# A change to a kernel

A Trainium2 kernel in Tile. Each change is traced through the code before it is run; then its result is given, and at the end why.

## The inputs

The reference program's inputs, by name, type and shape:

~~~text
x: float32 [1, 128, 256]
ctx_768: float32 [1, 12544, 192]
L0_xattn_Wq: float32 [256, 256]
L0_xattn_bq: float32 [256]
L0_xattn_Wk: float32 [192, 256]
L0_xattn_bk: float32 [256]
L0_xattn_Wv: float32 [192, 256]
L0_xattn_bv: float32 [256]
L0_xattn_W1: float32 [256, 512]
L0_xattn_b1: float32 [512]
L0_xattn_W2: float32 [512, 256]
L0_xattn_b2: float32 [256]
L0_attn_c_attn_w: float32 [256, 768]
L0_attn_c_attn_b: float32 [768]
L0_attn_c_proj_w: float32 [256, 256]
L0_attn_c_proj_b: float32 [256]
L0_ffn_Wg: float32 [256, 8]
L0_ffn_bg: float32 [8]
L0_ffn_W1: float32 [8, 256, 1024]
L0_ffn_b1: float32 [8, 1024]
L0_ffn_W2: float32 [8, 1024, 256]
L0_ffn_b2: float32 [8, 256]
L1_xattn_Wq: float32 [256, 1024]
L1_xattn_Wk: float32 [192, 1024]
L1_xattn_Wv: float32 [192, 1024]
L1_xattn_Wo: float32 [1024, 256]
L1_xattn_bo: float32 [256]
L1_attn_W: float32 [256, 256]
L1_ffn_router_kernel_DE: float32 [256, 8]
L1_ffn_kernel_gating_EDF: float32 [8, 256, 512]
L1_ffn_kernel_up_EDF: float32 [8, 256, 512]
L1_ffn_kernel_down_EFD: float32 [8, 512, 256]
~~~

## The kernel

This version passes the check below. Parts that the changes do not touch are left out, as marked.

~~~python
from contextlib import ExitStack, contextmanager
import concourse.bass as bass
import concourse.tile as tile
from concourse import mybir
from concourse.masks import make_identity
from concourse._compat import with_exitstack
F32 = mybir.dt.float32
AF = mybir.ActivationFunctionType
ALU = mybir.AluOpType
AX = mybir.AxisListType
P = 128
D = 256
C = 192
SK = 12544
NH = 16
NE = 8
KB = 512
SB = 1024
# ... lines 19 to 25 left out
def perceiver(ctx: ExitStack, tc: tile.TileContext, a: dict, out: bass.AP):
    nc = tc.nc
    const = ctx.enter_context(tc.tile_pool(name="const", bufs=1))
    ring = ctx.enter_context(tc.tile_pool(name="ring", bufs=RING))
    xp = ctx.enter_context(tc.tile_pool(name="xp", bufs=2))
    small = ctx.enter_context(tc.tile_pool(name="small", bufs=4))
    banks = {}
    @contextmanager
    def psum_pool(name, w):
        with tc.tile_pool(name=name, bufs=2, space=bass.MemoryType.PSUM) as pool:
            banks["pool"], banks["w"] = pool, w
            yield pool
    def ps_s(name):
        return banks["pool"].tile([P, 2, KB], F32, tag="s", name=name)
    def ps_w(name):
        return banks["pool"].tile([P, KB], F32, tag="w", name=name, bufs=banks["w"])
    def slot(name):
        return ring.tile([P, 2 * KB], F32, tag="p", name=name)
    def slot_weight(name, ap):
        k, n = ap.shape
# ... lines 46 to 48 left out
    ps_wide, ps_t, ps_mm = ps_s, ps_w, ps_w
    def weight(pool, name, ap, tag=None):
        k, n = ap.shape
# ... lines 52 to 54 left out
    def context_weight(pool, name, ap):
        n = ap.shape[1]
        lo = pool.tile([P, n], F32, tag=name + "_lo", name=name + "_lo")
        hi = pool.tile([P, n], F32, tag=name + "_hi", name=name + "_hi")
        nc.sync.dma_start(lo, ap[0:P, :])
        nc.sync.dma_start(hi[0:64, :], ap[P:C, :])
        nc.sync.dma_start(hi[64:P, :], ap[P:C, :])
        return lo, hi
# ... lines 63 to 77 left out
    for u in range(2):
        nc.vector.tensor_reduce(
            parity[:, u : u + 1], headmask.rearrange("p (i u) -> p u i", u=2)[:, u, :], AX.X, ALU.add
# ... lines 81 to 94 left out
    def add_row(ps, off, n, start=False, rows=rows):
        nc.tensor.matmul(ps, ones[0:1, :], rows[0:1, off : off + n], start=start, stop=True)
# ... lines 97 to 99 left out
    def layernorm(x, name, bank=None):
# ... lines 101 to 106 left out
        if bank is None:
            table(AF.Exp, name + "_table")
# ... lines 109 to 112 left out
        return xn, transposed(xp, xn, 2, name + "T", tag="xnT", bank=bank)
    def transposed(pool, t, n, name, tag, bank=None, **kw):
        tT = pool.tile([P, n, P], F32, tag=tag, name=name, **kw)
        for g in range(0, n, 4):
            m = min(4, n - g)
            pt = ps_t(f"{name}_ps{g}") if bank is None else bank
# ... lines 119 to 122 left out
    def residual(x, ps, name):
        y = xp.tile([P, D], F32, tag="x", name=name)
        nc.vector.tensor_tensor(y, ps, x, ALU.add)
        return y
    def normalised(pool, acc, hd, name):
# ... lines 128 to 130 left out
        nc.vector.tensor_tensor(
            o, acc[:, :, 0:hd], rden.unsqueeze(2).to_broadcast([P, NH, hd]), ALU.mult
        )
        return o.rearrange("p h d -> p (h d)")
    NS = (SK + SB - 1) // SB
    def load_context(pool, name, s, bufs, queue=None, place=None):
        k0 = s * SB
        n = min(SB, SK - k0)
        h = n // 2
        if place is None:
            lo = pool.tile([P, SB], F32, tag="ctx_lo", name=name + "_lo", bufs=bufs)
            hi = pool.tile([P, SB // 2], F32, tag="ctx_hi", name=name + "_hi", bufs=bufs)
        else:
            lo, hi = place(name + "_lo"), place(name + "_hi")
        queue = queue or nc.sync
        queue.dma_start(lo[:, :n], a["ctxT"][0:P, k0 : k0 + n])
        for r in range(2):
            queue.dma_start(
# ... lines 149 to 166 stand in the diff
        def tiled():
            for kc in range(h // P):
                ks = slice(kc * P, (kc + 1) * P)
# ... lines 170 to 183 stand in the diff
        m = src.shape[1]
        for i in range(m):
            nc.tensor.transpose(pt[:, i * P : (i + 1) * P], src[:, i, :], ident)
        return pt[:, : m * P].rearrange("p (m q) -> p m q", q=P)
    def spread_column(dst, col):
        nc.tensor.transpose(dst, col.to_broadcast([P, P]), ident)
    def evacuated(i, dst, src):
        if i:
            nc.scalar.copy(dst, src)
        else:
            nc.vector.tensor_copy(dst, src)
    def router(logits, name, then=None):
        nmax = small.tile([P, 1], F32, tag="r_nmax", name=name + "_nmax")
        nc.vector.tensor_reduce(nmax, logits, AX.X, ALU.max, negate=True)
        pr = small.tile([P, NE], F32, tag="r_e", name=name + "_e")
        nc.scalar.activation(pr, logits, AF.Exp, bias=nmax)
        tot = small.tile([P, 1], F32, tag="r_tot", name=name + "_tot")
        nc.vector.tensor_reduce(tot, pr, AX.X, ALU.add)
        rtot = small.tile([P, 1], F32, tag="r_rtot", name=name + "_rtot")
        nc.vector.reciprocal(rtot, tot)
        if then is not None:
# ... lines 205 to 208 left out
        for i in range(2):
            m = small.tile([P, 1], F32, tag=f"r_m{i}", name=f"{name}_m{i}")
            nc.vector.tensor_reduce(m, prob, AX.X, ALU.max)
            at = small.tile([P, NE], F32, tag=f"r_at{i}", name=f"{name}_at{i}")
            nc.vector.scalar_tensor_tensor(at, prob, m, rank, ALU.is_equal, ALU.mult)
            first = small.tile([P, 1], F32, tag=f"r_first{i}", name=f"{name}_first{i}")
            nc.vector.tensor_reduce(first, at, AX.X, ALU.max)
            oh = small.tile([P, NE], F32, tag=f"r_oh{i}", name=f"{name}_oh{i}")
            nc.vector.tensor_scalar(oh, at, first, None, ALU.is_equal)
            best.append((m, oh))
            if i == 0:
                rest = small.tile([P, NE], F32, tag="r_rest", name=name + "_rest")
                nc.vector.scalar_tensor_tensor(rest, oh, -2.0, prob, ALU.mult, ALU.add)
                prob = rest
        return best
    def combined(best, ws, scale, name):
# ... lines 225 to 227 left out
        nc.vector.scalar_tensor_tensor(w2, best[1][1], ws[1], w, ALU.mult, ALU.add)
# ... lines 229 to 231 left out
    with tc.tile_pool(name="l0w", bufs=1) as lw:
# ... lines 233 to 238 left out
        with tc.tile_pool(name="l0x", bufs=1) as work, ExitStack() as ps0:
            pp = ps0.enter_context(psum_pool("ps0", 2))
            AHEAD, LAG = 4, 13
            NV = 5
            sbs = [(j, s) for j in range(2) for s in range(NS)]
            groups = [(m, g) for m, (j, s) in enumerate(sbs) for g in range(min(SB, SK - s * SB) // 256)]
            per_octet = len(groups) // 2
            first = [t % per_octet % 10 == 0 for t in range(len(groups))]
            last = [t + 1 == len(groups) or first[t + 1] for t in range(len(groups))]
            range_of, start_of = [], []
            for t in range(len(groups)):
                if first[t]:
                    start_of.append(t)
                range_of.append(len(start_of) - 1)
            last_of = [t for t in range(len(groups)) if last[t]]
            kTs, ps, mx, spreads, kept, os, deferred = {}, {}, {}, {}, {}, {}, {}
# ... lines 255 to 265 left out
            def queries(j, xnT, pq):
# ... lines 267 to 271 left out
                nc.vector.tensor_scalar(
                    qT, pq[:, :P], cols[:, COL_BQ + j : COL_BQ + j + 1], 0.25, ALU.add, ALU.mult
# ... lines 274 to 276 left out
            def bank_m(name):
                return pp.tile([P, KB], F32, tag="m", name=name, bufs=1)
            def bank_o(name):
                return pp.tile([P, KB], F32, tag="o", name=name, bufs=1)
# ... lines 281 to 284 left out
            def pieces(t):
# ... lines 286 to 289 left out
                if g == 0:
                    ctxs[m] = load_context(work, f"x0_ctx{m}", s, 2, None if m else nc.scalar)
                    kTs[m] = work.tile([P, SB], F32, tag="kT", name=f"x0_kT{m}", bufs=3)
                lo, hi, h = ctxs[m]
# ... lines 294 to 296 left out
                filling = t < LAG - 1 + AHEAD
                def keys_out(r, src):
                    dst = kTs[m][:, r * h : (r + 1) * h]
                    if filling:
                        nc.scalar.activation(dst, src[:, :h], AF.Identity, bias=bias)
                    else:
                        nc.vector.tensor_scalar(dst, src[:, :h], bias, None, ALU.add)
# ... lines 304 to 307 left out
                def first_half(kind, make, w, evacuate):
                    bank = spare if kind == "v" and m < 2 else None
                    unit = make(f"x0_{kind}{m}", w, ctxs[m], j, bank)
                    tiled, whole, out = work_of[kind]
                    tiled.append(unit[1])
                    whole.append(lambda: unit[2](0))
                    out.append(lambda: evacuate(0, unit[0][0]))
                    deferred[m, kind] = lambda: unit[2](1), lambda: evacuate(1, unit[0][1])
                def second_half(kind):
                    for part, f in zip(work_of[kind][1:], deferred.pop((m, kind))):
                        part.append(f)
                short = s == NS - 1
                if g == 0:
                    first_half("k", project_keys, xwk, keys_out)
                if g == 1 or short:
                    second_half("k")
                if g == 2 or short:
                    first_half("v", project_values, xwv, values_out)
# ... lines 326 to 328 left out
            def scores(t):
                m, g = groups[t]
                st = [ps_s(f"x0_s{t}_{k}") for k in range(2)]
                for c in range(2):
                    ks = slice((2 * g + c) * P, (2 * g + c + 1) * P)
                    for i in range(4):
                        rs = slice(32 * i, 32 * i + 32)
                        nc.tensor.matmul(
                            st[i // 2][:, i % 2, 256 * c : 256 * c + 256], kTs[m][rs, ks],
                            qz[rs, sbs[m][0]].rearrange("p u q -> p (u q)"), start=True, stop=True,
                        )
                return st
            def keep(t, st):
                b = range_of[t]
                ps[t] = [slot(f"x0_p{t}_{k}") for k in range(2)]
                if t == start_of[b] + 1:
                    mx[b] = work.tile([P, 2, 2, KB], F32, tag="mx", name=f"x0_mx{b}")
                for k in range(2):
                    nc.scalar.copy(ps[t][k], st[k].rearrange("p a n -> p (a n)"))
                    if first[t]:
                        continue
                    m = mx[b][:, 1 - k]
                    old = ps[t - 1][1 - k].rearrange("p (a n) -> p a n", a=2) if t == start_of[b] + 1 else m
                    if b:
                        nc.vector.tensor_tensor(m, st[1 - k], old, ALU.max)
                if b == 0 and not first[t]:
                    for k in range(2):
                        m = mx[b][:, k]
                        new, old = (ps[i][k].rearrange("p (a n) -> p a n", a=2) for i in (t, t - 1))
                        nc.vector.tensor_tensor(m, new, old if t == 1 else m, ALU.max)
            def fold(b):
                spreads[b] = work.tile([P, 4, 256], F32, tag="spread", name=f"x0_spread{b}", bufs=2)
                for k in (1, 0):
                    dst, m = spreads[b][:, 2 * k : 2 * k + 2], mx[b][:, k].rearrange("p a (c n) -> p a c n", c=2)
                    if last_of[b] - start_of[b] < 9:
                        nc.vector.tensor_reduce(dst, m.rearrange("p a c n -> p a n c"), AX.X, ALU.max)
                    else:
                        nc.vector.tensor_tensor(dst, m[:, :, 0], m[:, :, 1], ALU.max)
# ... lines 367 to 395 left out
            def shift(engine, t, k, banks, by):
                if banks.stop > banks.start:
                    v = ps[t][k].rearrange("p (a c n) -> p a c n", a=2, c=2)[:, banks]
                    n = banks.stop - banks.start
                    engine.tensor_tensor(v, v, by[:, banks].unsqueeze(2).to_broadcast([P, n, 2, 256]), ALU.add)
# ... lines 401 to 406 left out
            def exponent(t, k):
                nc.scalar.activation(ps[t][k], ps[t][k], AF.Exp)
            def attend(t):
                m, g = groups[t]
                b = range_of[t]
                if first[t]:
                    os[b] = bank_o(f"x0_o{b}")
                p = ps.pop(t)
                v = vs[m % NV]
                for c in range(2):
                    for u in range(2):
                        for i in range(4):
                            n0 = KB * (i % 2) + 256 * c + P * u
                            nc.tensor.matmul(
                                os[b][32 * i : 32 * i + 32, u * P : (u + 1) * P],
                                v[:, 2 * g + c, 17 * (2 * i + u) : 17 * (2 * i + u) + 32],
                                p[i // 2][:, n0 : n0 + P],
                                start=(first[t] and c == 0 and u == 0), stop=(last[t] and c == 1),
                                skip_group_check=True,
                            )
# ... lines 427 to 452 left out
            with tc.manual_schedule():
                tiled, whole, k_out = pieces(0)
# ... lines 455 to 457 left out
                _, xnT = layernorm(x, "ln0", early[:, 0])
# ... lines 459 to 462 left out
                for t in range(len(groups) + LAG + 1):
# ... lines 464 to 469 left out
                    spread = range_spread(b) if b is not None else None
# ... lines 471 to 485 left out
                    ahead = [f for n in behind(t) for f in pieces(n)]
# ... lines 487 to 512 left out
            with tc.manual_schedule():
                xw1 = slot_weight("xw1", a["L0_xattn_W1"])
                xw2 = slot_weight("xw2", a["L0_xattn_W2"])
                pb = ps_mm("bvb_ps")
# ... lines 517 to 521 left out
                firstk, pairs = {}, {}
                def load_pair(n):
                    hi = slot(f"k0_hi{n}")
                    for s in range(n, min(n + 2, NS)):
                        k0, h = s * SB, min(SB, SK - s * SB) // 2
                        lo = slot(f"k0_lo{s}")
# ... lines 528 to 534 left out
                def first_keys():
                    for s in range(NS):
                        h = pairs[s][2]
                        pk, tiled, whole = project_keys(f"k0_{s}", kw, pairs[s], 0)
# ... lines 539 to 592 left out
                _, xnT = layernorm(x, "ln1")
        def expert_weights(e):
            return (
                [slot_weight(f"f0_w1_{e}_{c}", a["L0_ffn_W1"][e, c * P : (c + 1) * P]) for c in range(2)],
                [slot_weight(f"f0_w2_{e}_{c}", a["L0_ffn_W2"][e, c * 512 : (c + 1) * 512]) for c in range(2)],
            )
        experts = {}
        with tc.tile_pool(name="l0a", bufs=1) as work, tc.manual_schedule():
# ... lines 601 to 605 left out
            for j in (0, 2, 1, 3):
# ... lines 607 to 612 left out
                if j < 2:
                    qT = work.tile([P, P], F32, tag="qT", name=f"a0_qT{j}", bufs=2)
                    nc.vector.tensor_scalar(qT, pq[:, :P], b, 0.25, ALU.add, ALU.mult)
# ... lines 616 to 619 left out
            pv = ps_mm("a0_pv")
            for c in range(2):
                nc.tensor.matmul(pv[:, :D], xnT[:, c, :], caw[c][:, 0, 2 * D : 3 * D], start=(c == 0), stop=False)
            add_row(pv[:, :D], ROW_AV, D)
# ... lines 624 to 628 left out
            for g in range(2):
                for u in range(2):
                    for i in range(4):
                        rs = slice(32 * i, 32 * i + 32)
                        nc.tensor.matmul(
                            st[i // 2][:, i % 2, 2 * g + u, :], qz[rs, g, u, :], kT[rs, g, :], start=True, stop=True
                        )
            ps = []
            fill(1)
            for k in range(2):
                sm = work.tile([P, 8, P], F32, tag="sm", name=f"a0_sm{k}", bufs=2)
                nc.vector.tensor_tensor(
                    sm, st[k].rearrange("p a b n -> p (a b) n"), causal.unsqueeze(1).to_broadcast([P, 8, P]), ALU.add
# ... lines 642 to 644 left out
                p = work.tile([P, 8, P], F32, tag="ap", name=f"a0_p{k}", bufs=2)
                for e in range(8):
                    nc.scalar.activation(p[:, e], sm[:, e], AF.Exp, bias=nmax[:, e : e + 1])
                ps.append(p)
# ... lines 649 to 651 left out
            nc.vector.tensor_copy(v[:, :, 0:16], pv[:, :D].rearrange("p (h d) -> p h d", d=16))
            fill(4)
            load_pair(8)
            for g in range(2):
                pT = transposed(
                    work, ps[g].rearrange("p e n -> p (e n)"), 8, f"a0_pT{g}", tag="apT", bufs=2
# ... lines 658 to 679 left out
    lw = ctx.enter_context(tc.tile_pool(name="l1w", bufs=1))
# ... lines 681 to 685 left out
    with tc.tile_pool(name="l0f", bufs=2) as work, tc.manual_schedule():
        experts[2] = expert_weights(2)
        _, xnT = layernorm(x, "ln2")
# ... lines 689 to 702 left out
        def between(e, st):
            hb = work.tile([P, 8, P], F32, tag="hb", name=f"f0_hb{e}")
            b1 = cols[:, COL_B1 + 8 * e : COL_B1 + 8 * e + 8]
            nc.vector.tensor_tensor(hb, st, b1.unsqueeze(2).to_broadcast([P, 8, P]), ALU.add)
# ... lines 707 to 718 left out
        nc.vector.tensor_scalar(den, best[0][0], best[1][0], 1e-6, ALU.add, ALU.add)
# ... lines 720 to 722 left out
        hT = between(0, st)
        for e in range(NE):
            if e + 1 < NE:
                st = up(e + 1)
                nextT = between(e + 1, st)
# ... lines 728 to 735 left out
            if e == 0:
                pb = ps_mm("f0_pb")
                nc.tensor.matmul(pb[:, :D], weT, b2, start=True, stop=True)
                x = residual(x, pb[:, :D], "x3_b")
            if e + 3 < NE:
                experts[e + 3] = expert_weights(e + 3)
            elif e == NE - 1:
# ... lines 743 to 745 left out
            nc.vector.scalar_tensor_tensor(y, py[:, :D], we[:, e : e + 1], x, ALU.mult, ALU.add)
            x = y
            hT = nextT
    with tc.tile_pool(name="l1x", bufs=1) as work:
        ywk = context_weight(work, "ywk", a["L1_xattn_Wk"])
        ywv = context_weight(work, "ywv", a["L1_xattn_Wv"])
        PASSES, LAG = NH // 2, NS + 1
        periods = [(j, s) for j in range(PASSES) for s in range(NS)]
        NP = len(periods)
        ctxs, kTs, vs, ps, mx, sums, spreads, os = {}, {}, {}, {}, {}, {}, {}, {}
        folded, negm, final, ywo = {}, {}, {}, []
        qT = work.tile([P, 8, P], F32, name="x1_qT")
        with tc.manual_schedule():
            ywq = [slot_weight(f"ywq{c}", a["L1_xattn_Wq"][c * P : (c + 1) * P]) for c in range(2)]
            fill(2)
            _, xnT = layernorm(x, "ln3")
            fill(1)
            def queries(j0, j1):
                pq = ps_mm(f"x1_pq{j0}")
                for j in range(j0, j1):
                    for c in range(2):
                        nc.tensor.matmul(
                            pq[:, (j - j0) * P : (j - j0 + 1) * P], ywq[c][:, 0, j * P : (j + 1) * P],
                            xnT[:, c, :], start=(c == 0), stop=(c == 1),
                        )
                nc.vector.tensor_scalar(
                    qT[:, j0:j1, :].rearrange("p j n -> p (j n)"), pq[:, : (j1 - j0) * P], 0.125, None, ALU.mult
                )
            queries(0, 1)
        oT = work.tile([P, 8, P], F32, name="x1_oT")
        def tiles_of(s):
            n = min(SB, SK - s * SB) // P
            return [(0, 4), (4, 4)] if n == 8 else [(0, n)]
# ... lines 779 to 790 stand in the diff
                    nc.scalar.copy(dst, pk[r][:, :h])
# ... lines 792 to 803 stand in the diff
                )
            return tiled, whole, out
        def scores(t):
            j, s = periods[t]
            sts = []
            for i, (c0, n) in enumerate(tiles_of(s)):
                st = ps_s(f"x1_s{t}_{i}")
                for c in range(n):
                    ks = slice((c0 + c) * P, (c0 + c + 1) * P)
                    for u in range(2):
                        rs = slice(64 * u, 64 * u + 64)
                        nc.tensor.matmul(
                            st[:, u, c * P : (c + 1) * P], kTs[t][rs, ks], qT[rs, j, :], start=True, stop=True
                        )
                sts.append(st[:, :, : n * P])
# ... lines 819 to 825 stand in the diff
                mx[j] = work.tile([P, 2, KB], F32, tag="mx", name=f"x1_mx{j}")
            def copy(i):
                nc.scalar.copy(scores_kept(ps[t][i], sts[i].shape[2] // P), sts[i])
            def maximum(i):
                n = sts[i].shape[2] // P
                if s == 0 and i == 0:
# ... lines 832 to 846 stand in the diff
                between()
            if len(sts) == 2:
                maximum(1)
                copy(1)
            maximum(0)
        def fold(j):
            folded[j] = work.tile([P, 2, P], F32, tag="folded", name=f"x1_folded{j}")
            nc.vector.tensor_reduce(folded[j], mx[j].rearrange("p a (c q) -> p a q c", q=P), AX.X, ALU.max)
        def pass_maximum(j):
            pt = turned(ps_w(f"x1_mt{j}"), folded[j])
            negm[j] = small.tile([P, 2], F32, tag="negm", name=f"x1_negm{j}")
            nc.vector.tensor_reduce(negm[j], pt, AX.X, ALU.max, negate=True)
        def pass_spread(j):
            spreads[j] = work.tile([P, 2, P], F32, tag="spread", name=f"x1_spread{j}", bufs=2)
            if j == PASSES - 1:
# ... lines 862 to 885 stand in the diff
            o = final["both"][:, 0] if whole else ps_w(f"x1_o{t}")
            total = sum(n for c0, n in tiles_of(s))
            for p, (c0, n) in zip(ps[t], tiles_of(s)):
                for c in range(n):
                    for u in range(2):
                        us = slice(64 * u, 64 * u + 64)
                        n0 = KB * u + c * P
                        nc.tensor.matmul(
                            o[us, 0:P], vs[t][:, c0 + c, us], p[:, n0 : n0 + P],
                            start=(c0 + c == 0 and (s == 0 or not whole)),
                            stop=(c0 + c == total - 1 and (s == NS - 1 or not whole)), skip_group_check=True,
                        )
            return o
# ... lines 899 to 905 stand in the diff
                total = final["sums"]
                if s == NS - 1:
                    return
                if s == 0 and i == 0:
                    nc.vector.tensor_copy(total, scores_kept(p, n))
                    return
                if (s, i) == (NS - 2, len(tiles) - 1):
                    sums[j] = work.tile([P, 2, KB], F32, tag="wide", name="x1_allsums")
                nc.vector.tensor_tensor(sums.get(j, total), scores_kept(p, n), total, ALU.add)
                return
            v = p.rearrange("p (a c q) -> p a q c", a=2, q=P)[:, :, :, :n]
            part = work.tile([P, 2, P], F32, tag="part", name=f"x1_part{t}_{i}", bufs=3)
            nc.vector.tensor_reduce(part, v, AX.X, ALU.add)
            if s == 0 and i == 0:
                sums[j] = part
                return
            total = work.tile([P, 2, P], F32, tag="sums", name=f"x1_sums{t}_{i}", bufs=2)
            nc.gpsimd.tensor_tensor(total, sums[j], part, ALU.add)
            sums[j] = total
        def attended(t, o):
            j, s = periods[t]
            if j == PASSES - 1:
                return
            if s == 0:
                os[j] = work.tile([P, P], F32, tag="o", name=f"x1_oacc{j}", bufs=2)
                nc.vector.tensor_copy(os[j], o[:, 0:P])
            else:
                nc.vector.tensor_tensor(os[j], o[:, 0:P], os[j], ALU.add)
        def pass_end(j):
            pd = ps_w(f"x1_den{j}")
            parts = [(sums[j], c) for c in range(sums[j].shape[2] // P)]
            if j == PASSES - 1:
                n = tiles_of(NS - 1)[0][1]
                parts += [(scores_kept(ps[NP - 1][0], n), c) for c in range(n)]
            for i, (part, c) in enumerate(parts):
                for u in range(2):
                    nc.tensor.matmul(
                        pd[64 * u : 64 * u + 64, 0:P], ones[:, 0:64], part[:, u, c * P : (c + 1) * P],
                        start=(i == 0), stop=(i == len(parts) - 1), skip_group_check=True,
                    )
            if j < PASSES - 1:
                nc.vector.reciprocal(pd[:, 0:P], pd[:, 0:P])
                nc.vector.tensor_tensor(oT[:, j, :], os[j], pd[:, 0:P], ALU.mult)
            else:
                os[j] = work.tile([P, P], F32, tag="o", name=f"x1_rden{j}", bufs=2)
                nc.vector.reciprocal(os[j], pd[:, 0:P])
        def projected(j0, j1):
            for j in range(j0, j1):
# ... lines 954 to 961 stand in the diff
                if before == NP - 1:
                    pass_end(PASSES - 1)
                o = attend(before) if 0 <= before else None
                if 0 < t <= NP and periods[t - 1][1] == NS - 1:
                    pass_spread(periods[t - 1][0])
                if t == NP + 1:
                    context(t)
                    ywo.extend(
                        slot_weight(f"ywo{i}", a["L1_xattn_Wo"][512 * i : 512 * i + 512]) for i in range(2)
                    )
                if t == NP + 3:
                    for c in range(2):
                        nc.tensor.matmul(
                            final["both"][:, 1, D : 2 * D], ones, awT[:, c, :], start=(c == 0), stop=(c == 1)
                        )
                    projected(0, PASSES - 1)
                if t != NP + 1 and (NS <= t + 1 < NP or 0 <= e + 1 < NP):
                    context(t)
                k = keys(t + 1) if NS <= t + 1 < NP else None
                if t < NS:
                    kTs[t] = firstk[t]
                v = values(e + 1) if 0 <= e + 1 < NP else None
                sts = scores(t) if live else None
# ... lines 985 to 988 left out
                if 0 <= e < NP and periods[e][1] == 0:
                    shifted(e)
                if 0 <= e + 1 < NP and periods[e + 1][1]:
                    shifted(e + 1)
                late = 0 <= e < NP and periods[e][1] < 2
                if 0 <= e < NP and not late:
                    exponents(e)
                    if e == NP - 1:
                        table(AF.Sqrt, "ln4_table0")
                if o is not None:
                    added(before, 0)
                    if not end:
                        added(before, 1)
                    attended(before, o)
                short = k and v and periods[t + 1][1] == NS - 1
# ... lines 1004 to 1011 left out
                if live:
                    keep(t, sts, evicted if short else None)
                if t < NS:
# ... lines 1015 to 1017 left out
                if end:
                    fold(periods[t][0])
                if late:
                    exponents(e)
                if short:
                    k[2](0)
                elif k and v:
# ... lines 1025 to 1028 left out
                final_v = v and t == NP - 1
# ... lines 1030 to 1033 left out
                if end:
                    pass_maximum(periods[t][0])
                if o is not None:
                    if end:
                        added(before, 1)
                    del ps[before]
# ... lines 1040 to 1044 left out
                if 0 < before and periods[before - 1][1] == NS - 1:
                    pass_end(periods[before - 1][0])
            nc.vector.tensor_tensor(oT[:, PASSES - 1, :], final["both"][:, 0, 0:P], os[PASSES - 1], ALU.mult)
            projected(PASSES - 1, PASSES)
            py = final["both"][:, 1]
            add_row(py[:, :D], ROW_BO, D)
            x = residual(x, py[:, :D], "x4")
            wsum = final["both"][:, 1, D : 2 * D]
    with tc.tile_pool(name="l1a", bufs=1) as work, tc.manual_schedule():
        xn, xnT = layernorm(x, "ln4")
        ps = ps_mm("a1_ps")
        for c in range(2):
            nc.tensor.matmul(ps[:, :P], xnT[:, c, :], xnT[:, c, :], start=(c == 0), stop=(c == 1))
        nmax = small.tile([P, 1], F32, tag="s_nmax", name="a1_nmax")
        nc.vector.tensor_reduce(nmax, ps[:, :P], AX.X, ALU.max, negate=True)
# ... lines 1060 to 1062 left out
        nc.scalar.activation(ex, ps[:, :P], AF.Exp, bias=nb, scale=1.0 / 16.0)
        table(AF.Sqrt, "ln5_table0")
        tot = small.tile([P, 1], F32, tag="s_tot", name="a1_tot")
        nc.vector.tensor_reduce(tot, ex, AX.X, ALU.add)
# ... lines 1067 to 1073 left out
        nc.vector.tensor_reduce(vs, vac, AX.X, ALU.add)
# ... lines 1075 to 1077 left out
        nc.vector.tensor_reduce(ss, sp, AX.X, ALU.add)
        ss1 = small.tile([P, 1], F32, tag="s_ss1", name="a1_ss1")
        nc.vector.tensor_scalar(ss1, ss, 1e-9, None, ALU.add)
        rs = small.tile([P, 1], F32, tag="s_rs", name="a1_rs")
        nc.vector.reciprocal(rs, ss1)
        spn = work.tile([P, P], F32, name="a1_spn")
        nc.vector.tensor_scalar(spn, sp, rs, None, ALU.mult)
# ... lines 1085 to 1091 left out
        nc.vector.scalar_tensor_tensor(y, wsum, vs1, x, ALU.mult, ALU.add)
        x = y
    with tc.tile_pool(name="l1f", bufs=2) as work, tc.manual_schedule():
        _, xnT = layernorm(x, "ln5")
# ... lines 1096 to 1125 left out
        nc.scalar.activation(e2, dif, AF.Exp)
        table(AF.Silu, "f1_table")
        den = small.tile([P, 1], F32, tag="den", name="f1_den")
        nc.vector.tensor_scalar(den, e2, 1.0, None, ALU.add)
# ... lines 1130 to 1133 left out
        for e in range(NE):
# ... lines 1135 to 1143 left out
            nc.vector.scalar_tensor_tensor(y, py[:, :D], we[:, e : e + 1], x, ALU.mult, ALU.add)
# ... lines 1145 to 1189 left out
~~~

## The check

Each version is built for the chip and then run in the instruction-level simulator with its race detector on. The run must end, and the outputs must be finite and agree with the reference within bounds. A version can fail by a data race, a semaphore race, a deadlock, NaN or inf, wrong values, a read of memory that it has not written, or a refusal by the build. The simulator fills memory that was never written with NaN and refuses most reads of bytes that still belong to an earlier tile. Tile gives a tile its slot at its first write; tiles of one tag take their slots in the order in which the code first writes them, while other ready work may be reordered; a deadlock over slots is found when the kernel is built. The race detector takes semaphore waits and drains, with what follows from them, as order. Queue order serves between TensorE's matmuls and transposes, except in the row-tile case below; on another engine it does not order a compute instruction's write after an earlier compute instruction's read, whatever the distance. It also counts as data races, when nothing orders them, two engines on one PSUM bank and 32-partition quadrant, reads included; two matmuls from different row tiles of one tiling mode into one bank and quadrant; and two Pool instructions in which different Q7 cores both read or both write the same 16 partitions, the cores being counted from each operand's start partition. A wait on an engine's compute instruction covers its earlier compute instructions. Most reads of SBUF or PSUM bytes last written under another tensor's name are refused, padding included.

## Change 1, to the kernel above

~~~diff
--- before.py
+++ after.py
@@ -149,18 +149,18 @@
                 hi[64 * r : 64 * r + 64, :h], a["ctxT"][P:C, k0 + r * h : k0 + (r + 1) * h]
             )
         return lo, hi, h
-    def project_keys(name, wk, cx, j, bank=None):
+    def project_keys(name, wk, cx, j, bank=None, ahead=True):
         lo, hi, h = cx
         ps = [(bank or ps_w)(f"{name}_{r}") for r in range(2)]
         js = slice(j * P, (j + 1) * P)
         def tiled():
             for r in range(2):
                 rs = slice(64 * r, 64 * r + 64)
-                nc.tensor.matmul(ps[r][:, :h], wk[1][rs, js], hi[rs, :h], start=True, stop=False)
+                nc.tensor.matmul(ps[r][:, :h], wk[1][rs, js], hi[rs, :h], start=ahead, stop=not ahead)
         def whole(r):
-            nc.tensor.matmul(ps[r][:, :h], wk[0][:, js], lo[:, r * h : (r + 1) * h], start=False, stop=True)
+            nc.tensor.matmul(ps[r][:, :h], wk[0][:, js], lo[:, r * h : (r + 1) * h], start=not ahead, stop=ahead)
         return ps, tiled, whole
-    def project_values(name, wv, cx, j, bank=None):
+    def project_values(name, wv, cx, j, bank=None, ahead=True):
         lo, hi, h = cx
         ps = [(bank or ps_w)(f"{name}_{r}") for r in range(2)]
         js = slice(j * P, (j + 1) * P)
@@ -170,14 +170,14 @@
                 for r in range(2):
                     rs = slice(64 * r, 64 * r + 64)
                     nc.tensor.matmul(
-                        ps[r][:, ks], hi[rs, ks], wv[1][rs, js], start=(kc == 0), stop=False,
+                        ps[r][:, ks], hi[rs, ks], wv[1][rs, js], start=(ahead and kc == 0), stop=not ahead,
                         skip_group_check=True,
                     )
         def whole(r):
             for kc in range(h // P):
                 nc.tensor.matmul(
                     ps[r][:, kc * P : (kc + 1) * P], lo[:, r * h + kc * P : r * h + (kc + 1) * P],
-                    wv[0][:, js], start=False, stop=True, skip_group_check=True,
+                    wv[0][:, js], start=(not ahead and kc == 0), stop=ahead, skip_group_check=True,
                 )
         return ps, tiled, whole
     def turned(pt, src):
@@ -779,12 +779,12 @@
         def context(t):
             place = slot if t >= NP and (t - NP) % 3 == 2 else None
             ctxs[t] = load_context(work, f"x1_ctx{t}", (t + 1) % NS, 2, place=place)
-        def keys(t):
+        def keys(t, ahead=True):
             j, s = periods[t]
             kTs[t] = work.tile([P, SB], F32, tag="kT", name=f"x1_kT{t}", bufs=2)
             cx = ctxs[t - 1]
             h = cx[2]
-            pk, tiled, whole = project_keys(f"x1_k{t}", ywk, cx, j)
+            pk, tiled, whole = project_keys(f"x1_k{t}", ywk, cx, j, ahead=ahead)
             def out(r):
                 dst = kTs[t][:, r * h : (r + 1) * h]
                 if r:
@@ -792,12 +792,12 @@
                 else:
                     nc.vector.tensor_copy(dst, pk[r][:, :h])
             return tiled, whole, out
-        def values(t):
+        def values(t, ahead=True):
             j, s = periods[t]
             vs[t] = work.tile([P, 8, P], F32, tag="v", name=f"x1_v{t}", bufs=3)
             cx = ctxs[t + LAG - 2]
             n = cx[2] // P
-            pv, tiled, whole = project_values(f"x1_v{t}", ywv, cx, j)
+            pv, tiled, whole = project_values(f"x1_v{t}", ywv, cx, j, ahead=ahead)
             def out(r):
                 nc.scalar.copy(
                     vs[t][:, r * n : (r + 1) * n, :].rearrange("p k d -> p (k d)"), pv[r][:, : n * P]
@@ -819,7 +819,7 @@
             return sts
         def scores_kept(p, n):
             return p.rearrange("p (a n) -> p a n", a=2)[:, :, : n * P]
-        def keep(t, sts, between=None):
+        def keeping(t, sts):
             j, s = periods[t]
             ps[t] = [slot(f"x1_p{t}_{i}") for i in range(len(sts))]
             if s == 0:
@@ -832,15 +832,19 @@
                     return
                 old = scores_kept(ps[t][0], 4) if s == 0 else mx[j][:, :, : n * P]
                 nc.vector.tensor_tensor(mx[j][:, :, : n * P], sts[i], old, ALU.max)
-            if j == 0:
-                for i in range(len(sts)):
-                    copy(i)
-                for i in range(len(sts)):
-                    if s or i:
-                        n = sts[i].shape[2] // P
-                        m = mx[j][:, :, : n * P]
-                        old = scores_kept(ps[t][0], 4) if s == 0 else m
-                        nc.vector.tensor_tensor(m, scores_kept(ps[t][i], n), old, ALU.max)
+            def first_maximum(i):
+                if s or i:
+                    n = sts[i].shape[2] // P
+                    m = mx[j][:, :, : n * P]
+                    old = scores_kept(ps[t][0], 4) if s == 0 else m
+                    nc.vector.tensor_tensor(m, scores_kept(ps[t][i], n), old, ALU.max)
+            return copy, maximum if j else first_maximum
+        def keep(t, sts, between=None):
+            copy, maximum = keeping(t, sts)
+            if periods[t][0] == 0:
+                for f in (copy, maximum):
+                    for i in range(len(sts)):
+                        f(i)
                 return
             copy(0)
             if between is not None:
@@ -862,24 +866,38 @@
                 final["sums"] = ps_s("x1_sums")
                 final["both"] = ps_s("x1_both")
             pb = ps_w(f"x1_mb{j}")
-            if j == PASSES - 1:
-                final["spread"] = pb
+            final["spread"] = pb
             for u in range(2):
                 spread_column(pb[:, u * P : (u + 1) * P], negm[j][:, u : u + 1])
             nc.scalar.copy(spreads[j].rearrange("p u q -> p (u q)"), pb[:, : 2 * P])
+        done = set()
+        def once(*what):
+            new = what not in done
+            done.add(what)
+            return new
+        def shift(t, i, beside=False):
+            j, s = periods[t]
+            tiles = tiles_of(s)
+            if i >= len(tiles) or not once("shift", t, i):
+                return
+            n = tiles[i][1]
+            v = ps[t][i].rearrange("p (a c q) -> p a c q", a=2, q=P)[:, :, :n, :]
+            engine, by = nc.gpsimd, spreads[j]
+            if beside:
+                engine, by = nc.vector, final["spread"][:, : 2 * P].rearrange("p (u q) -> p u q", q=P)
+            engine.tensor_tensor(v, v, by.unsqueeze(2).to_broadcast([P, 2, n, P]), ALU.add)
         def shifted(t):
             j, s = periods[t]
-            for i, (p, (c0, n)) in enumerate(zip(ps[t], tiles_of(s))):
-                v = p.rearrange("p (a c q) -> p a c q", a=2, q=P)[:, :, :n, :]
-                engine, by = nc.gpsimd, spreads[j]
-                if j == PASSES - 1 and (i == 0 or s == 0):
-                    engine, by = nc.vector, final["spread"][:, : 2 * P].rearrange("p (u q) -> p u q", q=P)
-                engine.tensor_tensor(v, v, by.unsqueeze(2).to_broadcast([P, 2, n, P]), ALU.add)
+            for i in range(2):
+                shift(t, i, j == PASSES - 1 and (i == 0 or s == 0))
+        def exponent(t, i):
+            tiles = tiles_of(periods[t][1])
+            if i < len(tiles) and once("exponent", t, i):
+                v = scores_kept(ps[t][i], tiles[i][1])
+                nc.scalar.activation(v, v, AF.Exp)
         def exponents(t):
-            j, s = periods[t]
-            for p, (c0, n) in zip(ps[t], tiles_of(s)):
-                v = scores_kept(p, n)
-                nc.scalar.activation(v, v, AF.Exp)
+            for i in range(2):
+                exponent(t, i)
         def attend(t):
             j, s = periods[t]
             whole = j == PASSES - 1
@@ -899,7 +917,7 @@
         def added(t, i):
             j, s = periods[t]
             tiles = tiles_of(s)
-            if i >= len(tiles):
+            if i >= len(tiles) or not once("added", t, i):
                 return
             p, n = ps[t][i], tiles[i][1]
             if j == PASSES - 1:
@@ -954,8 +972,143 @@
                 nc.tensor.matmul(
                     final["both"][:, 1, :D], oT[:, j, :], ywo[j // 4][:, j % 4, :], start=(j == 0), stop=False
                 )
+        through = []
+        rest = []
+        def two_periods(t):
+            at = periods[t][1]
+            ends, ends_later, begins = at == NS - 1, at == NS - 2, at == 0
+            b = [t - LAG, t + 1 - LAG]
+            nx = [u + 2 for u in b]
+            j = periods[t][0] - begins
+            def first_part():
+                os_ = []
+                for u in b[: 1 if begins else 2]:
+                    if u >= 0:
+                        os_.append((u, attend(u)))
+                while through:
+                    pass_end(through.pop())
+                return os_
+            def taken(os_):
+                for u, o in os_:
+                    attended(u, o)
+                    del ps[u]
+                    if periods[u][1] == NS - 1:
+                        through.append(periods[u][0])
+            os_ = first_part()
+            context(t)
+            context(t + 1)
+            if not ends and not begins:
+                for u in nx[: 1 if ends_later else 2]:
+                    shifted(u)
+            kTs[t] = kTs.get(t) or firstk[t]
+            sts = scores(t)
+            k, v = keys(t + 1), values(t + 1 - NS)
+            k[0]()
+            v[0]()
+            if not begins:
+                while rest:
+                    added(*rest.pop(0))
+            taken(os_)
+            copy, maximum = keeping(t, sts)
+            copy(0)
+            two = len(sts) == 2
+            if begins or ends:
+                if begins:
+                    maximum(1)
+                    copy(1)
+                else:
+                    maximum(0)
+                    fold(j)
+                for f in k[1:]:
+                    for r in range(2):
+                        f(r)
+                pass_maximum(j)
+                v[1](0)
+                pass_spread(j)
+                v[1](1)
+                for r in range(2):
+                    v[2](r)
+                first, second = (b[1], nx) if begins else (nx[0], nx[1:])
+                shift(first, 0, True)
+                shift(first, 1)
+                for u in second:
+                    shifted(u)
+                while rest:
+                    added(*rest.pop(0))
+                exponents(first)
+                for i in range(2):
+                    added(first, i)
+                if begins:
+                    exponents(nx[0])
+                    added(nx[0], 0)
+            else:
+                for f in (k, v):
+                    for r in range(2):
+                        f[1](r)
+                if ends_later:
+                    k[2](1)
+                    for r in range(2):
+                        v[2](r)
+                maximum(1)
+                copy(1)
+                if ends_later:
+                    k[2](0)
+                    maximum(0)
+                    exponents(nx[0])
+                    for i in range(2):
+                        added(nx[0], i)
+                else:
+                    maximum(0)
+                    exponent(nx[0], 0)
+                    for r in range(2):
+                        k[2](r)
+                    exponent(nx[0], 1)
+                    for r in range(2):
+                        v[2](r)
+                    exponents(nx[1])
+                    for i in range(2):
+                        added(nx[0], i)
+                    added(nx[1], 0)
+            k, v = keys(t + 2, False), values(t + 2 - NS, False)
+            for f in (k, v):
+                for r in range(2):
+                    f[1](r)
+            if begins:
+                late = [(b[1], attend(b[1]))]
+            k[0]()
+            v[0]()
+            if ends:
+                exponent(nx[1], 0)
+            for r in range(2):
+                k[2](r)
+            for r in range(2):
+                v[2](r)
+            if begins:
+                taken(late)
+                added(nx[0], 1)
+            elif ends:
+                added(nx[1], 0)
+            elif not ends_later:
+                added(nx[1], 1)
+            sts = scores(t + 1)
+            copy, maximum = keeping(t + 1, sts)
+            copy(0)
+            if ends or begins:
+                exponents(nx[1])
+                rest.extend((nx[1], i) for i in range(2))
+            if len(sts) == 2:
+                maximum(1)
+                copy(1)
+            maximum(0)
+            if ends_later:
+                fold(j)
+        PAIRED = range(NS - 1, NP - 2)
         with tc.manual_schedule():
             for t in range(NP + LAG):
+                if t in PAIRED:
+                    if (t - PAIRED[0]) % 2 == 0:
+                        two_periods(t)
+                    continue
                 before, live = t - LAG, t < NP
                 e = before + 1
                 end = live and periods[t][1] == NS - 1
~~~

### Trace

1. Diff, hunk by hunk.
 - `project_keys`, `project_values`: `ahead` swaps which of `tiled` and `whole` opens the accumulation; PSUM tag "w", two banks each.
 - `keys`, `values`: pass `ahead` on; tags "kT" (2 bufs) and "v" (3 bufs).
 - `keep` is split into `keeping` (returns `copy` and `maximum`) and `keep`; ring slots, "mx".
 - `pass_spread`: `final["spread"] = pb` for every pass, one "w" bank.
 - `once`, `shift`, `exponent`: per-tile forms of the old loops; `added` becomes idempotent.
 - `two_periods` and `PAIRED`: two periods per trip for part of the loop; it touches "w", "s", "kT", "v", "ctx_*", "part", "sums" and the ring.

2. Constants. SK=12544 and SB=1024 give `NS` = 13, the last block holding 256 columns, so `tiles_of(12)` is `[(0, 2)]`. `PASSES` = 8, `LAG` = 14, `NP` = 104. `PAIRED` = range(12, 102): trips start at t = 12, 14, ..., 100. `ends` holds at t = 12, 38, 64, 90; `ends_later` at 24, 50, 76; `begins` at 26, 52, 78. Periods 102 and on use the old body, so the last pass's `final["sums"]` and `final["both"]` are not allocated inside a pair.

3. Do the swapped accumulations keep their sums? Keys with `ahead=False`: `whole(r)` has start=True, stop=False over `[:, :h]`; then `tiled` has start=False, stop=True on the same columns, and adds. Values: `whole` starts at kc==0 only. That clears the bank's written bits; kc=1..3 find them clear and overwrite; `tiled` then adds on all columns. The Trainium skill's PSUM page states these flag rules. Row tile r writes only `ps[r]`, so the two 64-row tiles never share a bank. Values are right.

4. Are contexts, keys and values matched? At t=14, `context(14)` loads block 2 and `context(15)` block 3. `keys(15)` reads `ctxs[14]`, and period 15 is s=2. `values(2)` reads `ctxs[2 + 14 - 2]` = `ctxs[14]`, and period 2 is s=2. `keys(16)` and `values(3)` read `ctxs[15]`, s=3. The two "ctx" buffers of the previous trip have had all their readers. This closes.

5. "kT" with 2 bufs: `kTs[t+2]` takes the slot of `kTs[t]`, read by `scores(t)` near the top, while `kTs[t+1]` waits for `scores(t + 1)`. "v" with 3 bufs at t=26: period 13 awaits its late attend, 14 and 15 are being written, and `vs[12]` has already been attended. Three live tiles fit exactly.

6. Ring and order of exponents. At t=26 `keeping(26)` finds periods 13..26 live, 27 slots, since period 25 has one tile. An ordinary trip's second `keeping` also has 14 live periods. The old body kept t after attending t-14, so it too needed 14 periods. Exponents: at t=24, period 12 is shifted, exponentiated and added; at t=26, 13 is shifted after `pass_spread(1)`, then 14 and 15. Each precedes its `attend`.

7. Does "sums", 2 bufs, lose the total of pass 0? At t=26, `added(13, 1)` takes the free slot, and `added(14, 0)` needs the slot of `sums[0]`, last read by `pass_end(0)` in the trip at t=28. GpSimd waits on a later PE instruction. The path to it is attends 14 and 15, whose shifts were issued on GpSimd before that add and whose exponents are on ScalarE. Vector's part tiles do not block it: the (14, 1) part takes the slot of the (13, 0) part, released by the first add. This wait is met without a cycle, if each engine keeps only its own order.

8. "w" supply. The "s" tag is `[P, 2, KB]` fp32, 4 KiB per partition, two banks, with `bufs=2`: four banks. PSUM has eight banks of 2 KiB per partition by the Trainium skill's PSUM page. Since `scores` uses "s" from the same pool, `banks["w"]` can be at most 4. The line that sets it is left out, but the limit does not depend on it.

9. First half of an ordinary trip, t=28: "w" is first written by o14, o15, the `pass_end` bank, k0, k1, v0, v1. PE stalls in `v[0]()` until `attended` on Vector releases o14 and o15. Before that Vector has `pass_end` and the `rest` adds, whose inputs come from earlier PE work. No cycle: the releases need nothing from PE behind the stall.

10. First half at t=26 (`begins`): o12, k0, k1, v0, v1; v1 waits for `attended(12)`. Then `for f in k[1:]` finishes the keys and evacuates them before `pass_maximum` takes a bank, and `pass_spread` takes another. `v[2]` frees v0 and v1; `shift(first, 0, True)` reads the spread bank on Vector and is its last reader. All four banks become free.

11. Second half at t=26. `for f in (k, v): for r in range(2): f[1](r)` runs `whole` for `keys(28, False)` and `values(15, False)`, first-writing four "w" tiles: k0, k1, v0, v1. All four banks are taken. Next is `late = [(b[1], attend(b[1]))]`, that is `attend(13)`. Period 13 is in pass 1, so `o` is `ps_w("x1_o13")`, a fifth "w" tile. Which line can free a bank for it?

12. The four tiles are released only by their outs, `k[2](r)` and `v[2](r)`. Those read sums that `k[0]()` and `v[0]()` complete, and both stand after `attend(13)` on TensorE. So `attend(13)` waits for an evacuation, the evacuation waits for `tiled`, and `tiled` waits behind `attend(13)` on PE. Unlike steps 7 and 9, the awaited work lies behind the stalled instruction on the same queue.

13. Could the order escape this? The Trainium skill's TensorE page says that matmuls stay in program order and only LDWEIGHTS is pulled ahead, so the queue itself cannot. A builder that moved `k[0]()` in front of the attend would escape, but the loop stands under `tc.manual_schedule()`, which by its name keeps the written order. An earlier bank cannot be free either: the older tiles were released before the four `whole` writes, and these took every bank.

14. Is this local to `begins`? In other trips the second half opens no bank between `whole` and `tiled`, so four suffice. At `ends` only an `exponent` follows. The three trips 26, 52 and 78 all have `attend(b[1])` outside the last pass, hence all take the fifth tile.

15. Operand check of the new Vector shift: `v` in SBUF, `by` in PSUM, output in SBUF, so one PSUM tensor input, which is legal. ScalarE's copy and Vector's read share the spread bank; Tile orders same-bank accesses within one tensor. The left-out block under `if t < NS:` (lines 1015 to 1017) is skipped at t=12; what it holds cannot be judged.

16. Weighing. Values, written bits, context matching and SBUF slots hold in the printed lines. The first fault is the slot cycle at t=26: four "w" banks hold unfinished groups while PE needs a fifth in front of the matmuls that finish them. It does not depend on timing and would be found when the kernel is built. The doubt left is whether the schedule may reorder PE work there. The forecast is a deadlock.

Verdict before the run: it deadlocks (chance of passing: 17 in 100).

### Result

The version deadlocked.

~~~text
DeadlockException: Deadlock detected!
Tile x1_o13_7440 (needed by I-7441, InstMatmult from kernel.py::911) is waiting for a slot of tag 'w' of pool 'ps1' (bufs=4); all of that tag's slots are held by x1_k28_0_7425, x1_k28_1_7426, x1_v15_0_7428, x1_v15_1_7429.
Tile x1_ctx29_hi_7548 (needed by I-7550, InstDMACopy from kernel.py::148) is waiting for a slot of tag 'ctx_hi' of pool 'l1x' (bufs=2); all of that tag's slots are held by x1_ctx27_hi_7335, x1_ctx28_hi_7543.
Tile x1_sums14_0_7422 (needed by I-7423, InstTensorTensor from kernel.py::941) is waiting for a slot of tag 'sums' of pool 'l1x' (bufs=2); all of that tag's slots are held by x1_sums12_0_7282, x1_sums13_1_7416.
If the tiles on a line above must be live at the same time, raise bufs= for their tag or give some of them another tag.
  line 1339, in kernel: with tile.TileContext(nc) as tc:
~~~

## Trying a fix

Steps 11 and 12 found this fault: `x1_o13` is the fifth "w" tile of the second half of trip 26, and the four holders, `x1_k28_0`, `x1_k28_1`, `x1_v15_0` and `x1_v15_1`, are finished only behind `attend(13)`. The attend belongs after `k[2]` and `v[2]`.

~~~diff
--- before.py
+++ after.py
@@ -1074,6 +1074,4 @@
                 for r in range(2):
                     f[1](r)
-            if begins:
-                late = [(b[1], attend(b[1]))]
             k[0]()
             v[0]()
@@ -1085,5 +1083,5 @@
                 v[2](r)
             if begins:
-                taken(late)
+                taken([(b[1], attend(b[1]))])
                 added(nx[0], 1)
             elif ends:
~~~

The tiled matmuls now run before the attend, so the evacuations can free a bank for `x1_o13`. Period 13 is still released before `scores(27)` and its ring slots. The "sums" wait on GpSimd should end at `pass_end(0)` in trip 28, whose inputs were shifted earlier; the "ctx_hi" wait is a consequence. Trips 52 and 78 take the same cure. The remaining risk is a later fault in the simulator, which this deadlock kept from running. Chance of passing: 82 in 100.

The patched version passed the check.

The pass confirms that moving `attend(13)` behind `k[2]` and `v[2]` ends the deadlock; the other two waits of the message went with it, "sums" still at `bufs=2`. The patched version was not run on a chip. The patch cures the fault and gives up only the late attend's place between `whole` and `tiled`. The same line serves trips 52 and 78; the printed code shows no other place to mend.

## Why change 1 failed

The deciding rule is in the check's text: a tile takes its slot at its first write, so an open accumulation keeps its bank until its closing matmuls have run and been read. The Trainium skill's TensorE page adds that matmuls keep program order. Before the change the old body called `attend(before)` ahead of `keys` and `values`, so in its printed lines no attend bank is first written between the two parts of a key or value sum of the same trip.

On a chip. The build stops while the instructions are being ordered, so no program exists and nothing reaches a chip.

The trace in hindsight. Step 12 decided it, on the bank count of steps 10 and 11. Step 9 passes over one wait: at t=28 the order is o14, o15, the `pass_end` bank, k0, k1, so the fifth tile is k1 and a first wait falls in `k[0]()`, for the `pass_end` bank, which the Vector work of `pass_end` frees; v0 and v1 then wait in `v[0]()` for o14 and o15, as the step says. The waits there still end, since the releases need no later TensorE work. Step 13 rested on a guess from the name `tc.manual_schedule()`; the result settles that no reordering rescued the attend. Step 8 left the value of `banks["w"]` open; the message gives `bufs=4`. Step 7's reading that the "sums" wait alone closes no cycle is borne out: the patched version passed with that tag's `bufs` unchanged.

To carry over. When a change puts other TensorE work between the opening and the closing matmuls of an accumulation, count the tiles of that PSUM tag held open between the two parts. Where `tc.manual_schedule()` keeps TensorE's written order, any new tile of the tag first written on TensorE in that gap must have a slot whose release does not depend on TensorE work queued behind that write, those closing matmuls included.
